# A change to a kernel

A Trainium2 kernel in raw Bass. Each change is traced through the code before it is run; then its result is given, and at the end why.

## The inputs

From the reference program:

~~~python
kernel_name = 'mk_seq_postln_d1_jaxref_r8_615207'
_drawn_inputs = setup_inputs
def setup_inputs(seed: int=0):
    np.random.seed(seed)
    _w = jnp.asarray
    def _L0_attn_setup():
        import jax, jax.numpy as jnp
        import numpy as np
        from jax import lax
        D_MODEL = 128
        N_HEADS = 8
        D_HEAD = 64
        D_INNER = N_HEADS * D_HEAD
        B, T = (4, 512)
        LN_EPS = 1e-05
        NORM_EPS = 1e-12
        key = jax.random.key(seed)
        ks = jax.random.split(key, 6)
        s_proj = (2.0 / (D_MODEL + D_INNER)) ** 0.5
        x = jax.random.normal(ks[0], (B, T, D_MODEL), jnp.float32)
        Wq = jax.random.normal(ks[1], (D_MODEL, D_INNER), jnp.float32) * s_proj
        Wk = jax.random.normal(ks[2], (D_MODEL, D_INNER), jnp.float32) * s_proj
        Wv = jax.random.normal(ks[3], (D_MODEL, D_INNER), jnp.float32) * s_proj
        Wa = jax.random.normal(ks[4], (D_MODEL, D_INNER), jnp.float32) * s_proj
        ba = jnp.full((D_INNER,), 3.0, jnp.float32)
        Wo = jax.random.normal(ks[5], (D_INNER, D_MODEL), jnp.float32) * s_proj
        gamma = jnp.ones((D_MODEL,), jnp.float32)
        beta = jnp.zeros((D_MODEL,), jnp.float32)
        return {'x': x, 'Wq': Wq, 'Wk': Wk, 'Wv': Wv, 'Wa': Wa, 'ba': ba, 'Wo': Wo, 'gamma': gamma, 'beta': beta}
    _L0_attn_in = _L0_attn_setup()
    def _L0_ffn_setup():
        import jax, jax.numpy as jnp
        import numpy as np
        H = 128
        F = 512
        E = 8
        K = 2
        B, S = (2, 128)
        key = jax.random.key(seed)
        k0, k1, k2, k3, k4 = jax.random.split(key, 5)
        s = 0.02
        x = jax.random.normal(k0, (B, S, H), dtype=jnp.float32)
        Wr = jax.random.normal(k1, (E, H), dtype=jnp.float32) * s
        W1 = jax.random.normal(k2, (E, H, F), dtype=jnp.float32) * s
        W3 = jax.random.normal(k3, (E, H, F), dtype=jnp.float32) * s
        W2 = jax.random.normal(k4, (E, F, H), dtype=jnp.float32) * s
        return {'x': x, 'Wr': Wr, 'W1': W1, 'W2': W2, 'W3': W3}
    _L0_ffn_in = _L0_ffn_setup()
    _d = {'L0_attn_x': _L0_attn_in['x'], 'L0_attn_Wq': _L0_attn_in['Wq'], 'L0_attn_Wk': _L0_attn_in['Wk'], 'L0_attn_Wv': _L0_attn_in['Wv'], 'L0_attn_Wa': _L0_attn_in['Wa'], 'L0_attn_ba': _L0_attn_in['ba'], 'L0_attn_Wo': _L0_attn_in['Wo'], 'L0_attn_gamma': _L0_attn_in['gamma'], 'L0_attn_beta': _L0_attn_in['beta'], 'L0_ffn_Wr': _L0_ffn_in['Wr'], 'L0_ffn_W1': _L0_ffn_in['W1'], 'L0_ffn_W2': _L0_ffn_in['W2'], 'L0_ffn_W3': _L0_ffn_in['W3']}
    _x0 = _d['L0_attn_x']
    _d['L0_attn_x'] = jax.random.normal(jax.random.fold_in(jax.random.key(seed), 1), (16, 256, 128), dtype=_x0.dtype)
    del _x0
    return _d
def setup_inputs(seed=0):
    import zlib
    import numpy as np
    out = dict(_drawn_inputs(seed))
    spreads = {'L0_attn_ba': (3.0, 0.2), 'L0_attn_gamma': (1.0, 0.2), 'L0_attn_beta': (0.0, 0.1)}
    factors = {'L0_ffn_Wr': 7.781, 'L0_ffn_W1': 6.858, 'L0_ffn_W2': 6.834, 'L0_ffn_W3': 6.823}
    for name, (base, spread) in spreads.items():
        noise = np.random.default_rng([zlib.crc32(name.encode()), seed]).standard_normal(out[name].shape)
        drawn = base * np.exp(spread * noise) if base else spread * noise
        out[name] = jnp.asarray(drawn.astype(out[name].dtype))
    for name, factor in factors.items():
        out[name] = (out[name] * factor).astype(out[name].dtype)
    return out
~~~

## The kernel

This version passes the check below. Parts that the changes do not touch are left out, as marked.

~~~python
import math
from contextlib import ExitStack
import concourse.bass as bass
import concourse.mybir as mybir
P = 128
F32 = mybir.dt.float32
I32 = mybir.dt.int32
F32R = mybir.dt.float32r
ALU = mybir.AluOpType
ACT = mybir.ActivationFunctionType
AXIS = mybir.AxisListType
LN_EPS = 1e-5
# ... lines 13 to 17 left out
def at_least(eng, sem, count):
    if isinstance(count, int) and count <= 0:
        return
    eng.wait_ge(sem, count)
def build(nc, x, wq, wk, wv, wa, ba_t, wo, gamma, beta, wr_t, w1, w2, w3, out):
    B, T, D = x.shape
    DI = wq.shape[1]
# ... lines 25 to 30 left out
    NT = B * T
    TPB = T // P
    NTILES = NT // P
    BLK = 512
    TB = BLK // P
    NBLK = NT // BLK
# ... lines 37 to 50 left out
    with ExitStack() as ctx:
# ... lines 52 to 94 left out
        wq_parts, wk_parts, wv_parts, wa_parts = ((sb_att(n + "_hi", [P, DI], F32R), sb_att(n + "_lo", [P, DI], F32R))
# ... lines 96 to 101 left out
        s_wa, s_wq, s_wk, s_wv, s_wo, s_wr = (sem(n + "_loaded") for n in ("wa", "wq", "wk", "wv", "wo", "wr"))
# ... lines 103 to 108 left out
        s_fill, s_pads, s_turn = sem("empty_rows_filled"), sem("empty_tiles_sent"), sem("pool_turn")
        s_sent = sem("rows_sent")
        m_first, m_pad, m_table = sem("m_first"), sem("m_pad"), sem("m_table")
        s_bn = sem("ln0_stats")
        s_ag = sem("ln0_aggregated")
        s_rs = sem("ln0_rstd")
        s_xh = sem("ln0_normalised")
        s_xt = sem("ln0_transposed")
        s_xn_whole = sem("xn_written")
        s_xn = sem("xn_split")
        s_w_high = sem("attention_weights_high")
        s_ws = sem("attention_weights_split")
        z_ready, q_ready, k_ready = sem("z_ready"), sem("q_ready"), sem("k_ready")
        v_ready, ss_ready = sem("v_ready"), sem("ss_ready")
        at_ready, av_done, o_ready, y_ready = sem("at_ready"), sem("av_done"), sem("o_ready"), sem("y_ready")
        z_done = sem("z_done")
        e_done, sp_done, sq_done = sem("e_done"), sem("sp_done"), sem("sq_done")
        eq_done, ek_done, o_copied = sem("eq_done"), sem("ek_done"), sem("o_copied")
        l_done, qd_done, kd_done = sem("l_done"), sem("qd_done"), sem("kd_done")
        masked, rn_done, vs_done = sem("masked"), sem("rn_done"), sem("vs_done")
        ss_done = sem("ss_done")
        y_done, rng_done = sem("y_done"), sem("rng_done")
        xs_done, lc_raw, lc_done = sem("xs_done"), sem("lc_raw"), sem("lc_done")
        s_fl = sem("flag_steps")
        s_flag_sum = sem("flag_sum")
        s_flag = sem("flag_ready")
        def load_table(number):
            nc.scalar.add_instruction(mybir.InstLoadActFuncSet(
                act_func_set_id=number, name=nc.get_next_instruction_name(),
                engine=mybir.EngineType.Activation, ins=[], outs=[]))
        def product(out, x_parts, w_parts):
            for k, (a, b) in enumerate(((0, 0), (0, 1), (1, 0))):
                mm = nc.tensor.matmul(out, x_parts[a], w_parts[b], start=k == 0, stop=k == 2)
            return mm
        def join_halves(dve, st, mean, var, tmp, done, base):
            nc.vector.tensor_tensor(mean[:], st[:, :, 1], st[:, :, 4], ALU.add).then_inc(done, 1)
            nc.vector.tensor_tensor(tmp[:], st[:, :, 1], st[:, :, 4], ALU.subtract).then_inc(done, 1)
            nc.vector.tensor_tensor(var[:], st[:, :, 2], st[:, :, 5], ALU.add).then_inc(done, 1)
            dve.wait_ge(done, base + 3)
            nc.vector.tensor_scalar(mean[:], mean[:], 0.5, None, ALU.mult).then_inc(done, 1)
            nc.vector.scalar_tensor_tensor(tmp[:], tmp[:], 0.25, tmp[:], ALU.mult, ALU.mult).then_inc(done, 1)
            dve.wait_ge(done, base + 5)
            nc.vector.scalar_tensor_tensor(var[:], var[:], 1.0 / D, tmp[:], ALU.mult, ALU.add).then_inc(done, 1)
        with nc.Block() as block, ExitStack() as c1:
            def sb1(name, shape, dt=F32):
                return c1.enter_context(nc.sbuf_tensor(name, shape, dt))
            def ps1(name, shape):
                return c1.enter_context(nc.psum_tensor(name, shape, F32))
            xs = sb1("xs_hi", [P, 2, T], F32R), sb1("xs_lo", [P, 2, T], F32R)
            sp = sb1("sp", [P, G, T])
            lsum = sb1("lsum", [P, G, T])
            lc = sb1("lc", [P, G, T])
            eq = lsum
            ek = lc
            k2 = sp
            qd = sb1("qd", [P, 2, G, T])
            kd = sb1("kd", [P, 2, G, T])
            vs = sb1("vs", [P, 2, TPB, DI])
            ss = sb1("ss", [P, TPB, H])
            rn = sb1("rn", [P, TPB, H])
            am = sb1("am", [P, 4, 3 * P])
            ob = sb1("ob", [P, G, T])
            NX = 4
            XT, BPX = NTILES // NX, NBLK // NX
            st0 = sb1("st0", [P, NTILES, 6])
            mean0, var0, rs0, tmp0 = (sb1(n, [P, NTILES]) for n in ("mean0", "var0", "rs0", "tmp0"))
            pA = ps1("pA", [P, G, T])
            pB = ps1("pB", [P, G * T])
            pAT = [ps1(f"pAT{i}", [P, 512]) for i in range(2)]
            pO = [ps1(f"pO{i}", [P, HG, T]) for i in range(2)]
            turned = [pO[a][:].rearrange("p h t -> p (h t)") for a in range(BPX)]
            pV = pB[:, :].rearrange("p (n c) -> p n c", n=TPB)
            pQ = pB[:, :].rearrange("p (g t) -> p g t", g=G)
            pSS = pAT[1][:, 0:TPB * H].rearrange("p (n h) -> p n h", n=TPB)
            pY = pAT[0][:, 0:TPB * D].rearrange("p (n d) -> p n d", n=TPB)
            def rows(loop_engine, step):
                step(0, 0)
                step(1, 1)
                with loop_engine.Fori(1, B // 2 - 1) as j:
                    step(2 * j, 0)
# ... lines 189 to 194 stand in the diff
                return (qd, kd)[blk // 2 % 2][:, 1].rearrange("p g t -> p (g t)")[:, blk % 2 * BLK:(blk % 2 + 1) * BLK]
            def of_part(n):
                return slice(n * XT, (n + 1) * XT)
            def is_last(i):
                return isinstance(i, int) and i == B - 1
            @block.sync
            def _(sync):
                for n in range(NX):
                    sync.dma_start(x_sb[:, of_part(n), :], x_d[:, of_part(n), :]).then_inc(s_x[n], 16)
                sync.dma_start(raw[3], wv).then_inc(s_wv, 16)
                sync.dma_start(wo_sb[:], wo.rearrange("(g p) d -> p g d", p=P)).then_inc(s_wo, 16)
                sync.dma_start(wr_sb[:], wr_t).then_inc(s_wr, 16)
                sync.dma_start(w1_lo[:].bitcast(F32), w1.rearrange("e h f -> h e f")).then_inc(s_wm, 16)
                sync.dma_start(w2_sb[:], w2.rearrange("e (c p) h -> p e c h", p=P)).then_inc(s_wm, 16)
            @block.tensor
            def _(pe):
                def turn_x(n):
                    for a in range(BPX):
                        blk = n * BPX + a
                        pe.wait_ge(s_xh, TB * (blk + 1))
                        at_least(pe, s_xn_whole, 2 * (blk - BPX + 1))
                        for t in range(TB):
                            mm = nc.tensor.transpose(turned[a][:, t * P:(t + 1) * P], y_sb[:, blk * TB + t, :], ident[:])
                        mm.then_inc(s_xt, 1)
                def project(dst, w, b):
                    for g in range(G):
                        mm = product(dst[:, g, :], [part[:, g * P:(g + 1) * P] for part in w],
                                     [part[:, bass.ds(b * T, T)] for part in xn])
                    return mm
                def gates(b):
                    at_least(pe, kd_done, b)
                    project(pA, wa_parts, b).then_inc(z_ready, 1)
                def queries(b):
                    at_least(pe, vs_done, b)
                    project(pQ, wq_parts, b).then_inc(q_ready, 1)
                def keys(b):
                    pe.wait_ge(z_done, G * (b + 1))
                    project(pA, wk_parts, b).then_inc(k_ready, 1)
                def v_norms(b, p):
                    pe.wait_ge(qd_done, b + 1)
                    pe.wait_ge(xs_done, 2 * (b + 1))
                    for n in range(TPB):
                        mm = product(pV[:, n, :], [part[:, p, n * P:(n + 1) * P] for part in xs],
                                     [part[:] for part in wv_parts])
                    mm.then_inc(v_ready, 1)
                    pe.wait_ge(sq_done, b + 1)
                    at_least(pe, masked, H * b)
                    for n in range(TPB):
                        for g in range(G):
                            mm = nc.tensor.matmul(pSS[:, n, :], k2[:, g, n * P:(n + 1) * P], head_sel[:, g, :],
                                                  start=g == 0, stop=g == G - 1)
                    mm.then_inc(ss_ready, 1)
                def scores(b, p, h):
                    if h == 0:
                        pe.wait_ge(kd_done, b + 1)
                        pe.wait_ge(qd_done, b + 1)
                        at_least(pe, y_done, b)
                    elif h == 1:
                        pe.wait_ge(ss_done, b + 1)
                    else:
                        pe.wait_ge(masked, H * b + h - 1)
                    g, r = h // HG, slice(DH * (h % HG), DH * (h % HG) + DH)
                    at = pAT[h % 2]
                    nc.tensor.matmul(at[:, 0:T], kd[r, p, g, 0:P], qd[r, p, g, :], start=True, stop=True)
                    nc.tensor.matmul(at[:, T:T + P], kd[r, p, g, P:T], qd[r, p, g, P:T],
                                     start=True, stop=True).then_inc(at_ready, 1)
                def values(b, p, h):
                    if h == 0:
                        pe.wait_ge(vs_done, b + 1)
                        at_least(pe, o_copied, 2 * b - 1)
                    if h == H // 2:
                        at_least(pe, o_copied, 2 * b)
                    pe.wait_ge(masked, H * b + h + 1)
                    g, r = h // HG, slice(DH * (h % HG), DH * (h % HG) + DH)
                    o = pO[g // 2][r, g % 2, :]
                    nc.tensor.matmul(o, vs[:, p, 0, h * DH:(h + 1) * DH], am[:, h % 4, 0:T],
                                     start=True, stop=False, skip_group_check=True)
                    mm = nc.tensor.matmul(o[:, P:T], vs[:, p, 1, h * DH:(h + 1) * DH], am[:, h % 4, T:T + P],
                                          start=False, stop=True, skip_group_check=True)
                    mm.then_inc(av_done, 1)
                def project_out(b):
                    pe.wait_ge(o_copied, 2 * b + 2)
                    pe.wait_ge(masked, H * b + H - 1)
                    for n in range(TPB):
                        for g in range(G):
                            mm = nc.tensor.matmul(pY[:, n, :], ob[:, g, n * P:(n + 1) * P], wo_sb[:, g, :],
                                                  start=g == 0, stop=g == G - 1)
                    mm.then_inc(y_ready, 1)
# ... lines 283 to 289 stand in the diff
                queries(0)
                pe.wait_ge(s_ws, 3)
                keys(0)
                turn_x(2)
                pe.wait_ge(s_const, CONSTS)
# ... lines 295 to 309 stand in the diff
                            scores(i, p, h + 2)
                        if h == 0 and not is_last(i):
                            keys(i + 1)
                    if not is_last(i):
                        v_norms(i + 1, 1 - p)
                    project_out(i)
                rows(pe, step)
            @block.scalar
            def _(act):
                act.dma_start(raw[0], wa).then_inc(s_wa, 16)
                act.dma_start(gamma_sb[:], gamma.rearrange("(p a) -> p a", a=1)).then_inc(s_affine, 16)
                act.dma_start(beta_sb[:], beta.rearrange("(p a) -> p a", a=1)).then_inc(s_affine, 16)
                act.dma_start(ba_sb[:], ba_t).then_inc(s_affine, 16)
                act.dma_start(raw[1], wq).then_inc(s_wq, 16)
                act.dma_start(raw[2], wk).then_inc(s_wk, 16)
                act.dma_start(w3_lo[:].bitcast(F32), w3.rearrange("e h f -> h e f")).then_inc(s_wm, 16)
                load_table(EXP_LN_SET)
                def deviations(n):
                    tl = of_part(n)
                    act.wait_ge(s_ag, 6 * (n + 1))
                    nc.scalar.activation(rs0[:, tl], var0[:, tl], ACT.Ln, bias=eps_sb[:, 0:1]).then_inc(s_rs, 1)
                    act.wait_ge(s_rs, 2 * n + 1)
                    nc.scalar.activation(rs0[:, tl], rs0[:, tl], ACT.Exp, scale=-0.5).then_inc(s_rs, 1)
                def write_xn(n):
                    for a in range(BPX):
                        blk = n * BPX + a
                        act.wait_ge(s_xt, blk + 1)
                        at_least(act, s_xn, blk - 3)
# ... lines 338 to 343 stand in the diff
                    act.wait_ge(e_done, b + 1)
                    nc.scalar.activation(sp[:], sp[:], ACT.Ln, bias=1.0).then_inc(sp_done, 1)
                def squares(b):
                    act.wait_ge(k_ready, b + 1)
                    act.wait_ge(l_done, b + 1)
                    nc.scalar.activation(k2[:], pA[:], ACT.Square).then_inc(sq_done, 1)
                def decays(b):
                    act.wait_ge(lc_done, b + 1)
                    nc.scalar.activation(eq[:], lc[:], ACT.Exp, scale=-1.0).then_inc(eq_done, 1)
                    act.wait_ge(rng_done, b + 1)
                    act.wait_ge(eq_done, b + 1)
                    nc.scalar.activation(ek[:], lc[:], ACT.Exp).then_inc(ek_done, 1)
                def norms(b):
                    act.wait_ge(ss_done, b + 1)
                    at_least(act, vs_done, b)
                    nc.scalar.activation(rn[:], ss[:], ACT.Ln, scale=SS_SCALE).then_inc(rn_done, 1)
                    act.wait_ge(rn_done, 2 * b + 1)
                    nc.scalar.activation(rn[:], rn[:], ACT.Exp, scale=-0.5, bias=log_scale[:, 0:1]).then_inc(rn_done, 1)
                def copy_out(b, j):
                    act.wait_ge(av_done, H * b + 4 * (j + 1))
                    if j == 0:
                        at_least(act, y_ready, b)
# ... lines 366 to 384 stand in the diff
                        squares(i + 1)
                        decays(i + 1)
                    copy_out(i, 0)
                    copy_out(i, 1)
                    if not is_last(i):
                        norms(i + 1)
                rows(act, step)
            @block.gpsimd
            def _(pool):
                nc.gpsimd.memset(ident[:], 0.0).then_inc(s_id0, 1)
                nc.gpsimd.memset(eps_sb[:], LN_EPS).then_inc(s_id0, 1)
                pool.wait_ge(s_id0, 2)
                nc.gpsimd.affine_select(out=ident[:], in_=ident[:], compare_op=ALU.not_equal, fill=1.0,
                                        base=0, pattern=[[-1, P]], channel_multiplier=1).then_inc(s_id, 1)
                nc.gpsimd.memset(causal[:], 1.0).then_inc(s_const0, 1)
                nc.gpsimd.memset(head_sel[:], 1.0).then_inc(s_const0, 1)
                nc.gpsimd.memset(ones_col[:], 1.0).then_inc(s_const0, 1)
                nc.gpsimd.memset(keep[:], 1.0).then_inc(s_const0, 1)
                nc.gpsimd.memset(log_scale[:], 0.5 * math.log(SS_SCALE)).then_inc(s_const0, 1)
                nc.gpsimd.iota(iota_i[:], pattern=[[1, E]], base=-E, channel_multiplier=0).then_inc(s_iota, 1)
                nc.gpsimd.memset(earlier[:], 1.0).then_inc(s_const0, 1)
                nc.gpsimd.memset(all_ones[:], 1.0).then_inc(s_const0, 1)
                nc.gpsimd.memset(ones8[:], 1.0).then_inc(s_const0, 1)
                nc.gpsimd.memset(empty[:], 0.0).then_inc(s_const0, 1)
                nc.gpsimd.iota(made_i[:], pattern=[[P, TOPK * NTILES + 1]], base=0, channel_multiplier=1).then_inc(s_iota, 1)
                nc.gpsimd.iota(table_i[:], pattern=[[1, NSLOT]], base=0, channel_multiplier=0).then_inc(s_iota, 1)
                nc.gpsimd.iota(lane_i[:], pattern=[[0, 1]], base=0, channel_multiplier=1).then_inc(s_iota, 1)
                pool.wait_ge(s_const0, 9)
                for c in (0, 2):
                    tri = causal[:, c * P:(c + 1) * P]
                    nc.gpsimd.affine_select(out=tri, in_=tri, compare_op=ALU.is_ge, fill=0.0,
                                            base=0, pattern=[[1, P]], channel_multiplier=-1).then_inc(s_const, 1)
                nc.gpsimd.affine_select(out=head_sel[:], in_=head_sel[:], compare_op=ALU.is_ge, fill=0.0,
                                        base=0, pattern=[[P, G], [-DH, H]],
                                        channel_multiplier=1).then_inc(s_const, 1)
                pool.wait_ge(s_const, 3)
                nc.gpsimd.affine_select(out=head_sel[:], in_=head_sel[:], compare_op=ALU.is_ge, fill=0.0,
                                        base=DH - 1, pattern=[[-P, G], [DH, H]],
                                        channel_multiplier=-1).then_inc(s_const, 1)
                nc.gpsimd.memset(keep[:, :, 0:1], 0.0).then_inc(s_const, 1)
                nc.gpsimd.affine_select(out=earlier[:], in_=earlier[:], compare_op=ALU.is_ge, fill=0.0,
                                        base=-1, pattern=[[1, P]], channel_multiplier=-1).then_inc(s_const, 1)
                pool.wait_ge(s_iota, 4)
                nc.gpsimd.tensor_copy(iota8[:], iota_i[:]).then_inc(s_const, 1)
                nc.gpsimd.tensor_copy(tile_no[:], table_i[:]).then_inc(s_const, 1)
                nc.gpsimd.tensor_copy(lane_f[:], lane_i[:]).then_inc(s_const, 1)
                nc.gpsimd.tensor_copy(empty[:, D + 1:D + 2], made_i[:, TOPK * NTILES:TOPK * NTILES + 1]).then_inc(s_const, 1)
                nc.gpsimd.tensor_copy(made_to[:].rearrange("p k n -> p (k n)"), made_i[:, 0:TOPK * NTILES]).then_inc(s_const, 1)
                pool.wait_ge(s_const, 11)
                nc.gpsimd.tensor_scalar(expert_no[:], iota8[:], float(E), None, ALU.add).then_inc(s_const, 1)
                nc.gpsimd.tensor_scalar(tile_edge[:], tile_no[:], float(P), None, ALU.mult).then_inc(s_const, 1)
                pool.wait_ge(s_const, 13)
# ... lines 437 to 447 stand in the diff
                        pool.wait_ge(s_xn_whole, 2 * (blk + 1))
                        nc.gpsimd.tensor_tensor(xn[1][:, c], whole(blk), xn[0][:, c].bitcast(F32),
                                                ALU.subtract).then_inc(s_xn, 1)
                def prepare(b, p):
# ... lines 452 to 469 stand in the diff
            @block.vector
            def _(dve):
                flat = "p g t -> p (g t)"
                def statistics(n):
                    tl = of_part(n)
                    dve.wait_ge(s_x[n], 16)
                    for t in range(n * XT, (n + 1) * XT):
                        nc.vector.bn_stats(st0[:, t, :], x_sb[:, t, :]).then_inc(s_bn, 1)
                    dve.wait_ge(s_bn, XT * (n + 1))
                    join_halves(dve, st0[:, tl], mean0[:, tl], var0[:, tl], tmp0[:, tl], s_ag, 6 * n)
                def normalise(n):
                    dve.wait_ge(s_rs, 2 * (n + 1))
# ... lines 482 to 487 stand in the diff
                    for g in range(G):
                        nc.vector.tensor_scalar(sp[:, g, :], pA[:, g, :], ba_sb[:, g:g + 1], GATE_FLOOR,
                                                ALU.add, ALU.max).then_inc(z_done, 1)
                def scan(b, p):
                    dve.wait_ge(sp_done, b + 1)
                    at_least(dve, qd_done, b)
                    nc.vector.tensor_tensor_scan(lsum[:].rearrange(flat), keep[:].rearrange(flat),
                                                 sp[:].rearrange(flat), 0.0, ALU.mult, ALU.add).then_inc(l_done, 1)
                def centre(b, p):
                    dve.wait_ge(l_done, b + 1)
                    at_least(dve, kd_done, b)
                    for g in range(G):
                        nc.vector.tensor_scalar(lc[:, g, :], lsum[:, g, :], lsum[:, g, P - 1:P], DECAY_LIMIT,
                                                ALU.subtract, ALU.min).then_inc(lc_raw, 1)
                    dve.wait_ge(lc_raw, G * (b + 1))
                    nc.vector.tensor_scalar(lc[:], lc[:], -DECAY_LIMIT, None, ALU.max).then_inc(lc_done, 1)
                def decay_q(b, p):
                    dve.wait_ge(q_ready, b + 1)
                    dve.wait_ge(eq_done, b + 1)
                    at_least(dve, at_ready, H * (b - 1))
                    nc.vector.tensor_tensor(qd[:, p], pQ, eq[:], ALU.mult).then_inc(qd_done, 1)
                def decay_k(b, p):
                    dve.wait_ge(sq_done, b + 1)
                    dve.wait_ge(ek_done, b + 1)
                    nc.vector.tensor_tensor(kd[:, p], pA[:], ek[:], ALU.mult).then_inc(kd_done, 1)
                def note_range(b, p):
                    dve.wait_ge(lc_done, b + 1)
                    nc.vector.tensor_copy(rng_sb[:, bass.ds(b, 1), :, :].rearrange("p a g e -> p (a g) e"),
                                          lc[:, :, 0:T:T - 1]).then_inc(rng_done, 1)
                def scale_v(b, p):
                    dve.wait_ge(ss_ready, b + 1)
                    at_least(dve, rn_done, 2 * b)
                    nc.vector.tensor_scalar(ss[:], pSS, NORM_EPS ** 2, None, ALU.max).then_inc(ss_done, 1)
                    dve.wait_ge(rn_done, 2 * b + 2)
                    dve.wait_ge(v_ready, b + 1)
                    at_least(dve, av_done, H * (b - 1))
                    nc.vector.tensor_tensor(vs[:, p].rearrange("p n (h d) -> p (n h) d", h=H),
                                            pB[:, :].rearrange("p (m d) -> p m d", d=DH),
                                            rn[:].rearrange("p n h -> p (n h)").unsqueeze(2).to_broadcast([P, TPB * H, DH]),
                                            ALU.mult).then_inc(vs_done, 1)
                def mask(b, h):
                    dve.wait_ge(at_ready, H * b + h + 1)
                    at_least(dve, av_done, H * b + h - 3)
                    nc.vector.tensor_tensor(am[:, h % 4, :], pAT[h % 2][:, 0:3 * P], causal[:],
                                            ALU.mult).then_inc(masked, 1)
                def residual(b):
                    dve.wait_ge(y_ready, b + 1)
                    nc.vector.scalar_tensor_tensor(y_sb[:, bass.ds(TPB * b, TPB), :], x_sb[:, bass.ds(TPB * b, TPB), :],
                                                   2.0, pY, ALU.mult, ALU.add).then_inc(y_done, 1)
                def step(i, p):
                    between = {-1: [gate_logits], 1: [scan], 2: [centre, note_range],
                               4: [decay_q], 5: [decay_k], 7: [scale_v]}
                    for h in range(-1, H):
                        if h >= 0:
                            mask(i, h)
                        if not is_last(i):
                            for stage_of_next in between.get(h, []):
                                stage_of_next(i + 1, 1 - p)
                    residual(i)
# ... lines 547 to 556 stand in the diff
                centre(0, 0)
                note_range(0, 0)
                normalise(2)
                decay_q(0, 0)
                decay_k(0, 0)
                normalise(3)
                scale_v(0, 0)
                rows(dve, step)
                dve.wait_ge(rng_done, B)
                nc.vector.tensor_tensor(rng_sb[:], rng_sb[:], rng_sb[:], ALU.mult).then_inc(s_fl, 1)
                dve.wait_ge(s_fl, 1)
                nc.vector.tensor_scalar(rng_sb[:], rng_sb[:], DECAY_LIMIT ** 2, None, ALU.is_lt).then_inc(s_fl, 1)
                dve.wait_ge(s_fl, 2)
                nc.vector.tensor_reduce(flag_f[:, 0:1], rng_sb[:].rearrange("p b g e -> p (b g e)"), AXIS.X,
                                        ALU.min).then_inc(s_fl, 1)
        with nc.Block() as block, ExitStack() as c2:
            pF = c2.enter_context(nc.psum_tensor("pF", [P, 512], F32))
            @block.tensor
            def _(pe):
                pe.wait_ge(s_fl, 3)
                nc.tensor.matmul(pF[0:1, 0:1], flag_f[:, 0:1], ones_col[:], start=True, stop=True).then_inc(s_flag_sum, 1)
            @block.vector
            def _(dve):
                dve.wait_ge(s_flag_sum, 1)
                nc.vector.tensor_copy(flag_i[0:1, :], pF[0:1, 0:1]).then_inc(s_flag, 1)
        with nc.Block() as block, ExitStack() as c3:
            def sb3(name, shape):
                return c3.enter_context(nc.sbuf_tensor(name, shape, F32))
            g_a = sb3("g_a", [P, T])
            g_k2 = sb3("g_k2", [P, T])
            g_q = sb3("g_q", [P, T])
            g_v = sb3("g_v", [P, T])
            g_n = sb3("g_n", [P, T])
            g_k = sb3("g_k", [P, T])
            g_kv, g_s, g_qs = sb3("g_kv", [P, T]), sb3("g_s", [P, T]), sb3("g_qs", [P, T])
            g_o = sb3("g_o", [P, G, T])
            same_head = sb3("same_head", [P, P])
            spread = sb3("spread", [P, HG, DH])
            place = sb3("place", [P, P])
            window = sb3("window", [P, 3 * DH])
            pz, pk, pq, pv, pn, pb, po, py = (c3.enter_context(nc.psum_tensor(f"g_p{n}", [P, 512], F32))
                                              for n in "zkqvnboy")
            g_const, g_proj, g_act, g_ss = sem("g_const"), sem("g_proj"), sem("g_act"), sem("g_ss")
            g_clamped, g_norm, g_in = sem("g_clamped"), sem("g_norm"), sem("g_in")
            g_sel, g_row, g_kv_done, g_s_done = sem("g_sel"), sem("g_row"), sem("g_kv_done"), sem("g_s_done")
            g_qs_done, g_summed, g_out = sem("g_qs_done"), sem("g_summed"), sem("g_out")
            g_y, g_y_done, g_z = sem("g_y"), sem("g_y_done"), sem("g_z")
            def out_of_range(eng):
                eng.wait_ge(s_flag, 1)
                return eng.If(eng.value_load(flag_i[0:1, 0:1]) < P)
            @block.gpsimd
            def _(pool):
                with out_of_range(pool):
                    nc.gpsimd.memset(same_head[:], 0.0).then_inc(g_const, 1)
                    nc.gpsimd.memset(window[:], 0.0).then_inc(g_const, 1)
                    pool.wait_ge(g_const, 2)
                    for hh in range(HG):
                        r = slice(hh * DH, hh * DH + DH)
                        nc.gpsimd.memset(same_head[r, r], 1.0).then_inc(g_const, 1)
                        nc.gpsimd.memset(window[r, DH * (1 + hh):DH * (1 + hh) + 1], 1.0).then_inc(g_const, 1)
            @block.tensor
            def _(pe):
                with out_of_range(pe):
                    pe.wait_ge(g_const, 2 + 2 * HG)
                    with pe.Fori(0, B) as b:
                        for g in range(G):
                            n = G * b + g
                            for dst, w in ((pz, wa_parts), (pk, wk_parts), (pq, wq_parts), (pv, wv_parts)):
                                mm = product(dst[:, 0:T], [part[:, g * P:(g + 1) * P] for part in w],
                                             [part[:, bass.ds(b * T, T)] for part in xn])
                            mm.then_inc(g_proj, 1)
                            pe.wait_ge(g_act, 4 * (n + 1))
                            nc.tensor.matmul(pn[:, 0:T], same_head[:], g_k2[:], start=True, stop=True).then_inc(g_ss, 1)
                            pe.wait_ge(g_in, n + 1)
                            def column(i, start, stop):
                                m = DH * n + i
                                pe.wait_ge(g_sel, 2 * (m + 1))
                                nc.tensor.matmul(pb[:, 0:T], spread[:].rearrange("p h d -> p (h d)"), g_v[:],
                                                 start=True, stop=True).then_inc(g_row, 1)
                                pe.wait_ge(g_qs_done, m + 1)
# ... lines 637 to 650 left out
            def _(act):
                with out_of_range(act):
                    with act.Fori(0, B) as b:
                        for g in range(G):
# ... lines 655 to 659 left out
                            nc.scalar.copy(g_q[:], pq[:, 0:T]).then_inc(g_act, 1)
                            nc.scalar.copy(g_v[:], pv[:, 0:T]).then_inc(g_act, 1)
# ... lines 662 to 708 left out
        with nc.Block() as block, ExitStack() as c4:
# ... lines 710 to 769 left out
            def _(act):
# ... lines 771 to 777 left out
                def copy_turned(n):
                    at_least(act, m_logits, n)
                    for a in range(2):
                        act.wait_ge(m_xt, 2 * n + a + 1)
                        nc.scalar.copy(x1T[:, a * HALF * P:(a + 1) * HALF * P], pT[a][:]).then_inc(m_x1T, 1)
                def second_rows(n):
                    tl = slice(n * TG, (n + 1) * TG)
                    nc.scalar.copy(stage[:, 1, tl, 0:D], stage[:, 0, tl, 0:D]).then_inc(m_x1b, 1)
# ... lines 786 to 789 left out
                for n in range(NG):
# ... lines 791 to 796 left out
                    for high, whole in parts(n):
                        nc.scalar.copy(high, whole.bitcast(F32)).then_inc(m_hi, 1)
# ... lines 799 to 823 left out
            def _(dve):
                def normalise(n):
# ... lines 826 to 831 left out
                    for t in range(n * TG, (n + 1) * TG):
                        nc.vector.tensor_scalar(stage[:, 0, t, 0:D], y_sb[:, t, :], mean[:, t:t + 1], rs[:, t:t + 1],
                                                ALU.subtract, ALU.mult).then_inc(m_x1, 1)
                def route(n):
# ... lines 836 to 846 left out
                    then(nc.vector.tensor_tensor(probs[:], logits(n), over(low[:]), ALU.subtract))
# ... lines 848 to 867 left out
                    for c, (high, whole) in enumerate(parts(n)):
                        dve.wait_ge(m_hi, 2 * n + c + 1)
                        nc.vector.tensor_tensor(whole, whole.bitcast(F32), high.bitcast(F32), ALU.subtract).then_inc(m_lo, 1)
                    dve.wait_ge(m_ranks, n + 1)
                    then(nc.vector.tensor_tensor_scan(upto[:].rearrange("p e t -> p (e t)"), restart[:].rearrange("p e t -> p (e t)"), total, 0.0, ALU.mult, ALU.add))
                    then(nc.vector.tensor_tensor(base[:].rearrange("p e t -> p (e t)"), upto[:].rearrange("p e t -> p (e t)"), total, ALU.subtract))
# ... lines 874 to 898 left out
                then(nc.vector.tensor_tensor(count[:], next_row[:], first_row[:], ALU.subtract))
# ... lines 900 to 903 left out
                then(nc.vector.tensor_tensor(tiles_from[:], tiles_to[:], ntile[:], ALU.subtract))
# ... lines 905 to 909 left out
                then(nc.vector.tensor_tensor(mine[:], mine[:], work[:], ALU.subtract))
# ... lines 911 to 913 left out
                then(nc.vector.tensor_tensor(work[:], num, each(tiles_from[:]), ALU.subtract))
                then(nc.vector.tensor_scalar(work[:], work[:], float(P), None, ALU.mult))
                then(nc.vector.tensor_tensor(work[:], work[:], each(first_row[:]), ALU.add))
                then(nc.vector.tensor_scalar(work[:], work[:], float(EMPTY_ROW), None, ALU.subtract))
# ... lines 918 to 921 left out
        with nc.Block() as block, ExitStack() as c5:
# ... lines 923 to 952 left out
            def tile(j, r, turn, by):
                if isinstance(j, int) and j + by >= NSLOT:
# ... lines 955 to 1013 left out
                        of_tile["this"] = expert(j)
                    down(j, r, of_tile["this"])
                    of_tile["this"], of_tile["next"] = of_tile["next"], after
                tiles(pe, step)
            @block.scalar
            def _(act):
                def high_x(j, r):
                    act.wait_ge(t_turned, j + 1)
                    at_least(act, t_up, j - 1)
                    nc.scalar.copy(x_hi[:, r % 2, :], pX[:, 0:P]).then_inc(t_x_hi, 1)
# ... lines 1024 to 1027 left out
                def copy_hidden(j, r):
                    act.wait_ge(t_ht, j + 1)
                    at_least(act, t_down, j - 1)
                    nc.scalar.copy(hT[:, r % 2], pH[:]).then_inc(t_hT, 1)
# ... lines 1032 to 1043 left out
            def _(dve):
                def low_x(j, r):
                    dve.wait_ge(t_x_hi, j + 1)
                    at_least(dve, t_up, j - 1)
                    nc.vector.tensor_tensor(x_lo[:, r % 2, :], pX[:, 0:P], x_hi[:, r % 2, :].bitcast(F32),
                                            ALU.subtract).then_inc(t_x_lo, 1)
# ... lines 1050 to 1088 left out
        with nc.Block() as block, ExitStack() as c6:
# ... lines 1090 to 1095 left out
            f_load = [sem(f"f_load{n}") for n in range(NBLK)]
# ... lines 1097 to 1102 left out
            def _(sp):
                made_v = made_d[0:TOPK * NT, :].rearrange("(k n p) d -> p k n d", p=P, k=TOPK)
                for n in range(NBLK):
# ... lines 1106 to 1108 left out
                for n in range(NBLK):
                    sp.wait_ge(f_fo, TB * (n + 1))
                    sp.dma_start(out_d[:, n * TB:(n + 1) * TB, :], fo[:, n % 4]).then_inc(f_out[n % 4], 16)
                for k in range(4):
                    sp.wait_ge(f_out[k], 16 * (NBLK // 4))
            @block.gpsimd
            def _(pool):
                for n in range(NBLK):
# ... lines 1117 to 1120 left out
            def _(act):
# ... lines 1122 to 1128 left out
                for n in range(NBLK):
                    if n + 1 < NBLK:
# ... lines 1131 to 1138 left out
            def _(dve):
# ... lines 1140 to 1150 left out
                for n in range(NBLK):
                    if n + 1 < NBLK:
# ... lines 1153 to 1180 left out
~~~

## The check

Each version is built for the chip and then run in the instruction-level simulator with its race detector on. The run must end, and the outputs must be finite and agree with the reference within bounds. A version can fail by a data race, a semaphore race, a deadlock, NaN or inf, wrong values, a read of memory that it has not written, or a refusal by the build. The simulator fills memory that was never written with NaN and refuses most reads of bytes that still belong to an earlier tile.

## Change 1, to the kernel above

~~~diff
--- before.py
+++ after.py
@@ -189,6 +189,7 @@
                     step(2 * j + 1, 1)
                 step(B - 2, 0)
                 step(B - 1, 1)
+            w_parts = wa_parts, wq_parts, wk_parts, wv_parts
             raw = [am[:].rearrange("p h c -> p (h c)")[:, k * DI:(k + 1) * DI] for k in range(3)]
             raw.append(ob[:].rearrange("p g t -> p (g t)")[:, 0:DI])
             def whole(blk):
@@ -283,7 +284,7 @@
                 pe.wait_ge(s_id, 1)
                 turn_x(0)
                 pe.wait_ge(s_ws, 1)
-                pe.wait_ge(s_xn, BPX)
+                pe.wait_ge(s_xn, 1)
                 gates(0)
                 turn_x(1)
                 pe.wait_ge(s_ws, 2)
@@ -295,15 +296,18 @@
                 pe.wait_ge(s_ws, 4)
                 v_norms(0, 0)
                 turn_x(3)
-                pe.wait_ge(s_xn, NBLK)
                 pe.wait_ge(s_wo, 16)
                 def step(i, p):
+                    if isinstance(i, int) and i == 1:
+                        pe.wait_ge(s_xn, NBLK)
                     if not is_last(i):
                         gates(i + 1)
                     scores(i, p, 0)
                     scores(i, p, 1)
                     if not is_last(i):
                         queries(i + 1)
+                    if isinstance(i, int) and i == 0:
+                        pe.wait_ge(s_xn_whole, 2 * NBLK)
                     for h in range(H):
                         values(i, p, h)
                         if h + 2 < H:
@@ -338,6 +342,9 @@
                         for to in (xn[0][:, blk * BLK:(blk + 1) * BLK], whole(blk)):
                             nc.scalar.activation(to, turned[a], ACT.Identity,
                                                  scale=gamma_sb[:, 0:1], bias=beta_sb[:, 0:1]).then_inc(s_xn_whole, 1)
+                def weights_high(n):
+                    act.wait_ge((s_wa, s_wq, s_wk, s_wv)[n], 16)
+                    nc.scalar.copy(w_parts[n][0][:], raw[n]).then_inc(s_w_high, 1)
                 def gates(b):
                     act.wait_ge(z_done, G * (b + 1))
                     nc.scalar.activation(sp[:], sp[:], ACT.Exp, scale=-1.0).then_inc(e_done, 1)
@@ -366,19 +373,23 @@
                     nc.scalar.copy(ob[:, 2 * j:2 * j + 2, :], pO[j][:]).then_inc(o_copied, 1)
                 act.wait_ge(s_id0, 2)
                 deviations(0)
+                weights_high(0)
                 deviations(1)
+                weights_high(1)
                 act.wait_ge(s_affine, 16 * 3)
                 write_xn(0)
+                weights_high(2)
                 deviations(2)
                 write_xn(1)
+                weights_high(3)
                 gates(0)
                 squares(0)
                 deviations(3)
                 write_xn(2)
                 decays(0)
-                write_xn(3)
                 act.wait_ge(s_const, CONSTS)
                 norms(0)
+                write_xn(3)
                 def step(i, p):
                     if not is_last(i):
                         gates(i + 1)
@@ -437,11 +448,6 @@
                 nc.gpsimd.tensor_scalar(first_row[:], expert_no[:], float(PART), None, ALU.mult).then_inc(s_const, 1)
                 pool.wait_ge(s_const, 14)
                 nc.gpsimd.dma_start(rows_d[EMPTY_ROW:NROWS, :], empty[:]).then_inc(s_fill, 16)
-                def split(n, w, loaded):
-                    pool.wait_ge(loaded, 16)
-                    nc.gpsimd.tensor_copy(w[0][:], raw[n]).then_inc(s_w_high, 1)
-                    pool.wait_ge(s_w_high, n + 1)
-                    nc.gpsimd.tensor_tensor(w[1][:], raw[n], w[0][:].bitcast(F32), ALU.subtract).then_inc(s_ws, 1)
                 def split_xn(n):
                     for blk in range(n * BPX, (n + 1) * BPX):
                         c = slice(blk * BLK, (blk + 1) * BLK)
@@ -452,18 +458,14 @@
                     at_least(pool, v_ready, b - 1)
                     for to, part in zip(xs, xn):
                         nc.gpsimd.tensor_copy(to[:, p, :], part[:, bass.ds(b * T, T)].bitcast(F32)).then_inc(xs_done, 1)
-                split(0, wa_parts, s_wa)
                 split_xn(0)
-                split(1, wq_parts, s_wq)
-                split(2, wk_parts, s_wk)
                 split_xn(1)
-                split(3, wv_parts, s_wv)
-                pool.wait_ge(s_xn, BPX)
+                pool.wait_ge(s_xn, 1)
                 prepare(0, 0)
+                prepare(1, 1)
                 split_xn(2)
                 split_xn(3)
                 pool.wait_ge(s_xn, NBLK)
-                prepare(1, 1)
                 with pool.Fori(1, B // 2) as j:
                     prepare(2 * j, 0)
                     prepare(2 * j + 1, 1)
@@ -482,6 +484,10 @@
                     for t in range(n * XT, (n + 1) * XT):
                         nc.vector.tensor_scalar(y_sb[:, t, :], x_sb[:, t, :], mean0[:, t:t + 1], rs0[:, t:t + 1],
                                                 ALU.subtract, ALU.mult).then_inc(s_xh, 1)
+                def weights_low(n):
+                    dve.wait_ge(s_w_high, n + 1)
+                    nc.vector.tensor_tensor(w_parts[n][1][:], raw[n], w_parts[n][0][:].bitcast(F32),
+                                            ALU.subtract).then_inc(s_ws, 1)
                 def gate_logits(b, p):
                     dve.wait_ge(z_ready, b + 1)
                     at_least(dve, ss_ready, b)
@@ -547,10 +553,14 @@
                 statistics(0)
                 statistics(1)
                 normalise(0)
+                weights_low(0)
+                weights_low(1)
                 statistics(2)
                 normalise(1)
+                weights_low(2)
                 dve.wait_ge(s_affine, 16 * 3)
                 gate_logits(0, 0)
+                weights_low(3)
                 statistics(3)
                 dve.wait_ge(s_const, CONSTS)
                 scan(0, 0)
~~~

### Trace

1. The diff, hunk by hunk.
- Names: `w_parts` is a tuple of the four weight pairs.
- PE prologue: the wait before `gates(0)` drops from `s_xn` ≥ BPX to ≥ 1.
- PE before and inside `step`: `pe.wait_ge(s_xn, NBLK)` moves to i == 1. In step 0, `s_xn_whole` ≥ 2·NBLK is added before the `values` loop (banks pO).
- ACT: `weights_high(n)` is new. It copies raw[n] to the high half and increments `s_w_high`.
- ACT prologue: four `weights_high` calls are placed, and `write_xn(3)` moves after `norms(0)`.
- Pool: `split` is removed, with its waits on the four load semaphores and on `s_w_high`.
- Pool prologue: the wait becomes `s_xn` ≥ 1, and `prepare(1, 1)` moves ahead of `split_xn(2)`.
- DVE: `weights_low(n)` is new, reading raw[n] and the high half, writing the low half, incrementing `s_ws`.
- DVE prologue: four `weights_low` calls are placed.

2. Sizes. B = 16, T = 256, so NT = 4096, NTILES = 32, NBLK = 8, TB = 4, BPX = 2, XT = 8, G = 4, H = 8. One xn block of 512 columns covers two batches: block 0 holds batches 0 and 1.

3. Weight split. Who writes the high half before DVE reads it? `weights_high(n)` waits for load n and increments `s_w_high`; `weights_low(n)` waits `s_w_high` ≥ n+1. ACT increments in order wa, wq, wk, wv, matching the `w_parts` order. PE waits `s_ws` 1 to 4 in the same order. The removed load waits reappear on ACT, and DVE inherits them through `s_w_high`. All operands are SBUF, starting at partition 0. ACT writes f32r in place of Pool, and f32r is what `product` reads.

4. Is raw overwritten too early? raw[0..2] lie in `am`, first written by `mask(0, h)`, which waits on `at_ready`. PE raises that after `s_ws` ≥ 4, which follows all four subtracts. raw[3] lies in `ob`, written by `copy_out(0, 0)` after `av_done` ≥ 4, later still on PE. The ACT reads precede `s_w_high` and hence `s_ws`. These are ordered by `pe.wait_ge(s_ws, 4)`.

5. Could the prologue deadlock?
- `weights_low(0)` and `weights_low(1)` on DVE need ACT past `deviations(1)`, which needs `s_ag` 12 from `statistics(0)` and `statistics(1)`, both earlier on DVE.
- `weights_low(2)` needs `write_xn(0)`, which needs `turn_x(0)`, which needs `normalise(0)`, earlier on DVE.
- `gate_logits(0, 0)` needs `gates(0)` on PE: `s_ws` 1 and `s_xn` 1, both reachable.
- `weights_low(3)` needs ACT past `write_xn(1)`, which needs `turn_x(1)`, after `gates(0)` on PE; its `normalise(1)` is already issued.
- ACT `norms(0)` waits `ss_done` 1 from `scale_v(0, 0)`, which needs `ss_ready` from `v_norms(0, 0)`, placed before `turn_x(3)`. `turn_x(3)` waits at most `s_xn_whole` ≥ 12, met by `write_xn(2)`. `normalise(3)` precedes `scale_v`.
- PE in step 0 waits for `s_xn_whole` 16 from `write_xn(3)`, which needs only `s_xt` 8 and `s_xn` ≤ 4. No cycle.

6. Are xn reads covered by `s_xn` ≥ 1? `gates(0)`, `queries(0)`, `keys(0)` use columns 0:256 of block 0; step 0 runs `gates(1)`, `queries(1)`, `keys(1)` on columns 256:512, still block 0. Pool's subtract on block 0 waited for `s_xn_whole` ≥ 2, so xn[0] is covered too. Step 1 reaches batch 2, in block 1, after the NBLK wait, which is active because `rows` calls `step(1, 1)` with an int. On Pool, `prepare(1, 1)` reads block 0 after its own wait of 1; the loop prepares wait for NBLK.

7. PSUM. `turned[a]` is pO[a]. `values(0, …)` writes pO; ACT reads it in `write_xn(3)`. The added `pe.wait_ge(s_xn_whole, 2 * NBLK)` stands before the first `values`, and 8 blocks × 2 = 16 increments mean every read has finished. That overlap is ordered. The scores before it use pAT, another pair of banks.

8. The old NBLK wait on PE also stood before all of step 0. What else did it order? `whole(blk)` is `(qd, kd)[blk // 2 % 2][:, 1]`: blocks 0, 1, 4, 5 are in qd[:, 1], and 2, 3, 6, 7 in kd[:, 1]. Pool reads them in `split_xn` by `tensor_tensor(xn[1][:, c], whole(blk), …)`.
Writers of the same bytes: ACT `write_xn`, and DVE `decay_q(b, 1)`, `decay_k(b, 1)`. In step (0, 0) DVE runs `stage_of_next(1, 1)`: at h = 4 `decay_q(1, 1)` writes qd[:, 1], at h = 5 `decay_k(1, 1)` writes kd[:, 1].

9. Question: is Pool's read of blocks 4 to 7 ordered before those writes? `decay_q(1, 1)` waits `q_ready` ≥ 2 and `eq_done` ≥ 2; `at_least(dve, at_ready, 0)` is skipped.
- `q_ready` 2 comes from `queries(1)`, gated by `vs_done` 1, in front of any full `s_xn` wait.
- `eq_done` 2 comes from ACT `decays(1)`, after `write_xn(3)`. In that, block 6 waits `s_xn` ≥ 3 and block 7 waits `s_xn` ≥ 4. This proves only that blocks 0 to 3 were split.
- `mask(0, 4)` before it waits `at_ready` 5; PE then has passed `s_xn_whole` 16, which counts ACT writes, not Pool reads.
- `v_norms(1, 1)` waits `xs_done` 4, given by `prepare(0, 0)` and `prepare(1, 1)`. Both now precede `split_xn(2)` on Pool, so 4 says nothing about blocks 4 to 7.
Nothing else from Pool is waited on in step 0. The full `s_xn` 8 is awaited only by Pool itself and by PE at i == 1, after the step 0 PE work on which DVE depends.

10. `decay_k(1, 1)` waits `sq_done` 2 and `ek_done` 2, both ACT. `squares(1)` needs `k_ready` 2 from `keys(1)`, issued after the step 0 `s_xn_whole` wait. Again only ACT's writes of blocks 6 and 7 are known complete. Pool's reads of kd[:, 1] begin no earlier than those writes, and no semaphore makes DVE see them finished.

11. Does timing close it? Several ACT and PE operations usually lie between `write_xn(3)` and `decay_q(1, 1)`, so Pool probably finishes first and values would likely be right. The Trainium skill says engines are independent processors that synchronise only through semaphores, so a likely interval is not an order. In the version before, PE held `s_xn` ≥ 8 ahead of step 0 scores, and the masks before `decay_q(1, 1)` carried that order to DVE.

12. Remaining places. ACT's own overwrite of `whole(blk)` by blocks 4 to 7 is guarded by `at_least(act, s_xn, blk - 3)`. Slot 0 of qd and kd, written by `decay_q(0, 0)` and `decay_k(0, 0)`, does not overlap `whole`. Later steps follow the NBLK wait.

13. Weighing. The splits, the prologue order and pO close. The open fault is write-after-read on qd[:, 1] and kd[:, 1] between Pool's `split_xn(2)` and `split_xn(3)` and DVE's `decay_q(1, 1)` and `decay_k(1, 1)`. It is unordered on every schedule, so the race detector is expected to report it; wrong values would need an unlucky delay on Pool. The forecast is a data race.

Verdict before the run: it fails with a data race (chance of passing: 9 in 100).

### Result

The version failed with a data race.

~~~text
RaceCondition: Single-core race (core 0)
WRITE(qd) without proper synchronization with prior op READ(qd) which is Pool instruction #45, but this WRITE is only synchronized with Pool instructions through #42.
Prior Instruction I-1212 :  PL TensorTensor wait:S[xn_written]>=10 out=[dt.float32r@xn_lo_set+2048:[[4096, 128], [1, 512]]] in=[dt.float32@qd_set+1024:[[2048, 128], [1, 512]], dt.float32@xn_hi_set+2048:[[4096, 128], [1, 512]]] op=AluOpType.subtract  update:S[xn_split]++1
Current Instruction I-1434 : DVE TensorTensor wait:S[eq_done]>=2 out=[dt.float32@qd_set+1024:[[2048, 128], [1, 1024]]] in=[dt.float32@pB_set:[[1024, 128], [1, 1024]], dt.float32@lsum_set:[[1024, 128], [1, 1024]]] op=AluOpType.mult  update:S[qd_done]++1
~~~

## Trying a fix

Step 9 found this. The READ(qd) at `xn_written` >= 10 is Pool's subtract on block 4; the WRITE(qd) at `eq_done` >= 2 is `decay_q(1, 1)`. DVE must wait for `s_xn` 8 there; placed in `decay_q(1, 1)`, that wait also covers step 10's `decay_k(1, 1)`.

~~~diff
--- before.py
+++ after.py
@@ -509,4 +509,6 @@
                     nc.vector.tensor_scalar(lc[:], lc[:], -DECAY_LIMIT, None, ALU.max).then_inc(lc_done, 1)
                 def decay_q(b, p):
+                    if isinstance(b, int) and b == 1:
+                        dve.wait_ge(s_xn, NBLK)
                     dve.wait_ge(q_ready, b + 1)
                     dve.wait_ge(eq_done, b + 1)
~~~

All eight Pool subtracts finish before DVE overwrites either borrowed half. The count is reachable: the last split needs `write_xn(3)`, which needs `turn_x(3)`, `normalise(3)` and `scale_v(0, 0)`, all issued before DVE's step 0, and `prepare(1, 1)` has only counts already reached at printed places. A new deadlock is therefore unlikely. The remaining risk is a second ordering fault behind the first, or one in a left-out line. Chance of passing: 90 in 100.

The patched version passed the check.

The run confirms that the reported pair is ordered and that the added wait brings no deadlock; the patched version was not run on a chip. The patch cures the fault. Count 6 would do for blocks 4 and 5 in `decay_q(1, 1)`, with 8 before `decay_k(1, 1)`; the one wait also holds `decay_q(1, 1)` for blocks 6 and 7, whose bytes it does not write. The forecast's "all issued before DVE's step 0" misplaces `turn_x(3)`: PE issues it, ahead of its own step 0.

## Why change 1 failed

The rule is the checker's, applied in the message to this pair: one engine's write must be synchronised with another engine's earlier reads of the same bytes.

In the passing kernel `pe.wait_ge(s_xn, NBLK)` stood before step 0, and `queries(1)` and the scores carried it to DVE. The change moved it to i == 1.

A chip is exposed too: engines synchronise only through semaphores, and a late Pool would subtract from query products. That corruption is not run.

The trace in hindsight. The forecast before the change's run was right. Step 9 decided it: it followed the waits of `decay_q(1, 1)` and of the mask before it, and found `s_xn` proven only to 4. Its remark on `v_norms(1, 1)` is true but beside the point: that function first waits `qd_done` 2, which `decay_q(1, 1)` itself raises, so it could not order anything ahead of that write. Recounted and holding: blocks 0, 1, 4, 5 in qd and 2, 3, 6, 7 in kd; 8 × 2 = 16 increments of `s_xn_whole`; at most 12 in `turn_x(3)`.

Step 10's kd pair is not named by the message; the patched version orders it through the same DVE wait. That version's pass also settles, for the simulator, the absence of deadlock in step 5 and the pO ordering in step 7. Steps 9 and 10 rest on printed lines. Two sentences are too wide. In step 5 `weights_low(0)` needs ACT only past `deviations(0)`, because `weights_high(0)` stands ahead of `deviations(1)`. In step 10 only Pool's reads of blocks 6 and 7 follow ACT's writes of those blocks; its reads of blocks 2 and 3 in kd[:, 1] come earlier and are covered by `s_xn` 4. Neither changes the forecast.

To carry over. When a wait is moved later or replaced by a narrower one, list every buffer it protected, including scratch borrowed from another tensor through a helper such as `whole(blk)`. For each later writer of those bytes, check that some wait, on that writer's engine or carried to it by a chain of waits, counts the reader's completions and not only the completions of the scratch's own writer.
